# Rework of the conditioning prologue: PSUM bank assignment, the first hidden product, and the order of the splits feeding the first expert step

A Trainium2 kernel in raw Bass, reviewed for correctness before it was run.

## The reference

~~~python
import numpy as np
import jax
import jax.numpy as jnp
def _softmax(x, axis=-1):
    return jax.nn.softmax(x, axis=axis)
def _gelu(x):
    return jax.nn.gelu(x, approximate=True)
def _silu(x):
    return jax.nn.silu(x)
def _sigmoid(x):
    return jax.nn.sigmoid(x)
def _layernorm(x, axis=-1, eps=1e-05):
    m = jnp.mean(x, axis=axis, keepdims=True)
    v = jnp.var(x, axis=axis, keepdims=True)
    return (x - m) / jnp.sqrt(v + eps)
def _scatter_add(tgt, idx, src, axis=0):
    return tgt.at[idx].add(src)
def _segment_sum(src, seg, n):
    return jax.ops.segment_sum(src, seg, n)
kernel_name = 'mk_adaln_ffn_d2_seqx_r8_ef1dfe'
def setup_inputs(seed: int=0):
    np.random.seed(seed)
    _w = jnp.asarray
    def _rec_inputs():
        import jax
        import jax.numpy as jnp
        _rk = jax.random.key(seed)
        x = -0.0003929 + 0.9999 * jax.random.normal(jax.random.fold_in(_rk, 1), (8, 256, 128), jnp.float32)
        _lenS = 256 - jax.random.randint(jax.random.fold_in(_rk, 7), (8,), 0, max(1, 256 // 4) + 1, jnp.int32)
        _lenS2 = 256 - jax.random.randint(jax.random.fold_in(_rk, 8), (8,), 0, max(1, 256 // 4) + 1, jnp.int32)
        itok_B_0_7 = jax.random.randint(jax.random.fold_in(_rk, 11), (8,), 0, 8, jnp.int32)
        itok_B_0_3 = jax.random.randint(jax.random.fold_in(_rk, 12), (8,), 0, 4, jnp.int32)
        return (x, itok_B_0_7, itok_B_0_3)
    x, itok_B_0_7, itok_B_0_3 = _rec_inputs()
    def _L0_cond_setup():
        import jax, jax.numpy as jnp
        import numpy as np
        B, S, D, F = (32, 64, 128, 512)
        R_COMMON, R_DOMAIN, E = (16, 16, 8)
        ALPHA = 2.0
        def _expert_lora(x, expert_ids, Wa, Wb):
            Ab = Wa[expert_ids]
            Bb = Wb[expert_ids]
            low = jnp.einsum('bsd,brd->bsr', x, Ab)
            return ALPHA * jnp.einsum('bsr,bor->bso', low, Bb)
        key = jax.random.key(seed)
        ks = jax.random.split(key, 12)
        sd = lambda k, shape: jax.random.normal(k, shape, dtype=jnp.float32) * (1.0 / np.sqrt(shape[-1]))
        return {'hidden_states': jax.random.normal(ks[0], (B, S, D), dtype=jnp.float32), 'expert_ids': jax.random.randint(ks[1], (B,), 0, E, dtype=jnp.int32), 'wi': sd(ks[2], (F, D)), 'wo': sd(ks[3], (D, F)), 'common_wi_a': sd(ks[4], (R_COMMON, D)), 'common_wi_b': sd(ks[5], (F, R_COMMON)), 'common_wo_a': sd(ks[6], (R_COMMON, F)), 'common_wo_b': sd(ks[7], (D, R_COMMON)), 'experts_wi_a': sd(ks[8], (E, R_DOMAIN, D)), 'experts_wi_b': sd(ks[9], (F, R_DOMAIN)) * jnp.ones((E, 1, 1)) * 0.0 + sd(ks[9], (E, F, R_DOMAIN)), 'experts_wo_a': sd(ks[10], (E, R_DOMAIN, F)), 'experts_wo_b': sd(ks[11], (E, D, R_DOMAIN))}
    _L0_cond_all = _L0_cond_setup()
    _L0_cond_in = {k: v for k, v in _L0_cond_all.items() if k in ('wi', 'wo', 'common_wi_a', 'common_wi_b', 'common_wo_a', 'common_wo_b', 'experts_wi_a', 'experts_wi_b', 'experts_wo_a', 'experts_wo_b')}
    del _L0_cond_all
    def _L0_ffn_setup():
        import jax, jax.numpy as jnp
        import numpy as np
        B, S, H, F, E, R, TOPK = (4, 256, 128, 512, 4, 4, 2)
        def _more_forward(x, Wg, bg, W1, b1, W2, b2):
            b, s, h = x.shape
            cur = x
            for r in range(R):
                flat = cur.reshape(-1, h)
                logits = flat @ Wg[r] + bg[r]
                vals, idx = jax.lax.top_k(logits, TOPK)
                w = jax.nn.softmax(vals, axis=-1)
                cw = jnp.sum(jax.nn.one_hot(idx, E, dtype=flat.dtype) * w[..., None], axis=1)
                hmid = jax.nn.gelu(jnp.einsum('nh,ehf->enf', flat, W1) + b1[:, None, :])
                y = jnp.einsum('enf,efh->enh', hmid, W2) + b2[:, None, :]
                out = jnp.einsum('ne,enh->nh', cw, y)
                cur = cur + out.reshape(b, s, h)
            return cur
        key = jax.random.key(seed)
        ks = jax.random.split(key, 8)
        scale = 0.02
        return {'x': jax.random.normal(ks[0], (B, S, H), dtype=jnp.float32), 'Wg': jax.random.normal(ks[1], (R, H, E), dtype=jnp.float32) * scale, 'bg': jnp.zeros((R, E), dtype=jnp.float32), 'W1': jax.random.normal(ks[2], (E, H, F), dtype=jnp.float32) * scale, 'b1': jnp.zeros((E, F), dtype=jnp.float32), 'W2': jax.random.normal(ks[3], (E, F, H), dtype=jnp.float32) * scale, 'b2': jnp.zeros((E, H), dtype=jnp.float32)}
    _L0_ffn_all = _L0_ffn_setup()
    _L0_ffn_in = {k: v for k, v in _L0_ffn_all.items() if k in ('Wg', 'bg', 'W1', 'b1', 'W2', 'b2')}
    del _L0_ffn_all
    def _L1_cond_setup():
        import jax, jax.numpy as jnp
        import numpy as np
        D = 128
        RANK = 16
        ALPHA = 16.0
        SCALING = ALPHA / RANK
        N_LANG = 4
        B, S = (32, 256)
        key = jax.random.key(seed)
        k1, k2, k3, k4, k5 = jax.random.split(key, 5)
        x = jax.random.normal(k1, (B, S, D), dtype=jnp.float32)
        language_ids = jax.random.randint(k2, (B,), 0, N_LANG, dtype=jnp.int32)
        lora_A = jax.random.normal(k3, (N_LANG, RANK, D), dtype=jnp.float32) * 0.02
        lora_B = jax.random.normal(k4, (N_LANG, D, RANK), dtype=jnp.float32) * 0.02
        lang_embed = jax.random.normal(k5, (N_LANG, D), dtype=jnp.float32) * 0.02
        return {'x': x, 'language_ids': language_ids, 'lora_A': lora_A, 'lora_B': lora_B, 'lang_embed': lang_embed}
    _L1_cond_all = _L1_cond_setup()
    _L1_cond_in = {k: v for k, v in _L1_cond_all.items() if k in ('lora_A', 'lora_B', 'lang_embed')}
    del _L1_cond_all
    def _L1_ffn_setup():
        import jax, jax.numpy as jnp
        import numpy as np
        D_IN, D_HID = (128, 512)
        def _ternary(key, shape):
            return jax.random.randint(key, shape, -1, 2).astype(jnp.float32)
        def _tlin(x, w, s):
            return jnp.einsum('bsi,oi->bso', x, w) * s
        key = jax.random.key(seed)
        ks = jax.random.split(key, 12)
        inv = lambda fan: 1.0 / np.sqrt(fan).astype(np.float32)
        return {'x': jax.random.normal(ks[0], (4, 256, D_IN), dtype=jnp.float32), 'w1_w': _ternary(ks[1], (D_HID, D_IN)), 'w1_s': jax.random.uniform(ks[2], (D_HID,), dtype=jnp.float32) * inv(D_IN), 'w2_w': _ternary(ks[3], (D_HID, D_IN)), 'w2_s': jax.random.uniform(ks[4], (D_HID,), dtype=jnp.float32) * inv(D_IN), 'h1_w': _ternary(ks[5], (D_HID, D_HID)), 'h1_s': jax.random.uniform(ks[6], (D_HID,), dtype=jnp.float32) * inv(D_HID), 'h2_w': _ternary(ks[7], (D_HID, D_HID)), 'h2_s': jax.random.uniform(ks[8], (D_HID,), dtype=jnp.float32) * inv(D_HID), 'w3_w': _ternary(ks[9], (D_IN, D_HID)), 'w3_s': jax.random.uniform(ks[10], (D_IN,), dtype=jnp.float32) * inv(D_HID)}
    _L1_ffn_all = _L1_ffn_setup()
    _L1_ffn_in = {k: v for k, v in _L1_ffn_all.items() if k in ('w1_w', 'w1_s', 'w2_w', 'w2_s', 'h1_w', 'h1_s', 'h2_w', 'h2_s', 'w3_w', 'w3_s')}
    del _L1_ffn_all
    return {'x': x, 'itok_B_0_7': itok_B_0_7, 'itok_B_0_3': itok_B_0_3, 'L0_cond_wi': _L0_cond_in['wi'], 'L0_cond_wo': _L0_cond_in['wo'], 'L0_cond_common_wi_a': _L0_cond_in['common_wi_a'], 'L0_cond_common_wi_b': _L0_cond_in['common_wi_b'], 'L0_cond_common_wo_a': _L0_cond_in['common_wo_a'], 'L0_cond_common_wo_b': _L0_cond_in['common_wo_b'], 'L0_cond_experts_wi_a': _L0_cond_in['experts_wi_a'], 'L0_cond_experts_wi_b': _L0_cond_in['experts_wi_b'], 'L0_cond_experts_wo_a': _L0_cond_in['experts_wo_a'], 'L0_cond_experts_wo_b': _L0_cond_in['experts_wo_b'], 'L0_ffn_Wg': _L0_ffn_in['Wg'], 'L0_ffn_bg': _L0_ffn_in['bg'], 'L0_ffn_W1': _L0_ffn_in['W1'], 'L0_ffn_b1': _L0_ffn_in['b1'], 'L0_ffn_W2': _L0_ffn_in['W2'], 'L0_ffn_b2': _L0_ffn_in['b2'], 'L1_cond_lora_A': _L1_cond_in['lora_A'], 'L1_cond_lora_B': _L1_cond_in['lora_B'], 'L1_cond_lang_embed': _L1_cond_in['lang_embed'], 'L1_ffn_w1_w': _L1_ffn_in['w1_w'], 'L1_ffn_w1_s': _L1_ffn_in['w1_s'], 'L1_ffn_w2_w': _L1_ffn_in['w2_w'], 'L1_ffn_w2_s': _L1_ffn_in['w2_s'], 'L1_ffn_h1_w': _L1_ffn_in['h1_w'], 'L1_ffn_h1_s': _L1_ffn_in['h1_s'], 'L1_ffn_h2_w': _L1_ffn_in['h2_w'], 'L1_ffn_h2_s': _L1_ffn_in['h2_s'], 'L1_ffn_w3_w': _L1_ffn_in['w3_w'], 'L1_ffn_w3_s': _L1_ffn_in['w3_s']}
def reference(x, itok_B_0_7, itok_B_0_3, L0_cond_wi, L0_cond_wo, L0_cond_common_wi_a, L0_cond_common_wi_b, L0_cond_common_wo_a, L0_cond_common_wo_b, L0_cond_experts_wi_a, L0_cond_experts_wi_b, L0_cond_experts_wo_a, L0_cond_experts_wo_b, L0_ffn_Wg, L0_ffn_bg, L0_ffn_W1, L0_ffn_b1, L0_ffn_W2, L0_ffn_b2, L1_cond_lora_A, L1_cond_lora_B, L1_cond_lang_embed, L1_ffn_w1_w, L1_ffn_w1_s, L1_ffn_w2_w, L1_ffn_w2_s, L1_ffn_h1_w, L1_ffn_h1_s, L1_ffn_h2_w, L1_ffn_h2_s, L1_ffn_w3_w, L1_ffn_w3_s):
    import jax
    import jax.numpy as jnp
    def _L0_cond_ref(hidden_states, expert_ids, wi, wo, common_wi_a, common_wi_b, common_wo_a, common_wo_b, experts_wi_a, experts_wi_b, experts_wo_a, experts_wo_b):
        import jax, jax.numpy as jnp
        import numpy as np
        B, S, D, F = (32, 64, 128, 512)
        R_COMMON, R_DOMAIN, E = (16, 16, 8)
        ALPHA = 2.0
        def _expert_lora(x, expert_ids, Wa, Wb):
            Ab = Wa[expert_ids]
            Bb = Wb[expert_ids]
            low = jnp.einsum('bsd,brd->bsr', x, Ab)
            return ALPHA * jnp.einsum('bsr,bor->bso', low, Bb)
        x = hidden_states
        hidden_i = jnp.einsum('bsd,fd->bsf', x, wi)
        hidden_i += ALPHA * jnp.einsum('bsr,fr->bsf', jnp.einsum('bsd,rd->bsr', x, common_wi_a), common_wi_b)
        hidden_i += _expert_lora(x, expert_ids, experts_wi_a, experts_wi_b)
        hidden_i = jax.nn.relu(hidden_i)
        hidden_o = jnp.einsum('bsf,df->bsd', hidden_i, wo)
        hidden_o += ALPHA * jnp.einsum('bsr,dr->bsd', jnp.einsum('bsf,rf->bsr', hidden_i, common_wo_a), common_wo_b)
        hidden_o += _expert_lora(hidden_i, expert_ids, experts_wo_a, experts_wo_b)
        return hidden_o
    def _L0_ffn_ref(x, Wg, bg, W1, b1, W2, b2):
        import jax, jax.numpy as jnp
        import numpy as np
        B, S, H, F, E, R, TOPK = (4, 256, 128, 512, 4, 4, 2)
        def _more_forward(x, Wg, bg, W1, b1, W2, b2):
            b, s, h = x.shape
            cur = x
            for r in range(R):
                flat = cur.reshape(-1, h)
                logits = flat @ Wg[r] + bg[r]
                vals, idx = jax.lax.top_k(logits, TOPK)
                w = jax.nn.softmax(vals, axis=-1)
                cw = jnp.sum(jax.nn.one_hot(idx, E, dtype=flat.dtype) * w[..., None], axis=1)
                hmid = jax.nn.gelu(jnp.einsum('nh,ehf->enf', flat, W1) + b1[:, None, :])
                y = jnp.einsum('enf,efh->enh', hmid, W2) + b2[:, None, :]
                out = jnp.einsum('ne,enh->nh', cw, y)
                cur = cur + out.reshape(b, s, h)
            return cur
        return _more_forward(x, Wg, bg, W1, b1, W2, b2)
    def _L1_cond_ref(x, language_ids, lora_A, lora_B, lang_embed):
        import jax, jax.numpy as jnp
        import numpy as np
        D = 128
        RANK = 16
        ALPHA = 16.0
        SCALING = ALPHA / RANK
        N_LANG = 4
        B, S = (32, 256)
        A = lora_A[language_ids]
        Bm = lora_B[language_ids]
        emb = lang_embed[language_ids]
        t = jnp.einsum('bsd,brd->bsr', x, A)
        lora_out = jnp.einsum('bsr,bdr->bsd', t, Bm) * SCALING
        return lora_out + emb[:, None, :]
    def _L1_ffn_ref(x, w1_w, w1_s, w2_w, w2_s, h1_w, h1_s, h2_w, h2_s, w3_w, w3_s):
        import jax, jax.numpy as jnp
        import numpy as np
        D_IN, D_HID = (128, 512)
        def _ternary(key, shape):
            return jax.random.randint(key, shape, -1, 2).astype(jnp.float32)
        def _tlin(x, w, s):
            return jnp.einsum('bsi,oi->bso', x, w) * s
        h = jax.nn.silu(_tlin(x, w1_w, w1_s)) * _tlin(x, w2_w, w2_s)
        h = jax.nn.gelu(_tlin(h, h1_w, h1_s), approximate=False)
        h = jax.nn.gelu(_tlin(h, h2_w, h2_s), approximate=False)
        return _tlin(h, w3_w, w3_s)
    x = x + _L0_ffn_ref(_L0_cond_ref(x, itok_B_0_7, L0_cond_wi, L0_cond_wo, L0_cond_common_wi_a, L0_cond_common_wi_b, L0_cond_common_wo_a, L0_cond_common_wo_b, L0_cond_experts_wi_a, L0_cond_experts_wi_b, L0_cond_experts_wo_a, L0_cond_experts_wo_b), L0_ffn_Wg, L0_ffn_bg, L0_ffn_W1, L0_ffn_b1, L0_ffn_W2, L0_ffn_b2)
    x = x + _L1_ffn_ref(_L1_cond_ref(x, itok_B_0_3, L1_cond_lora_A, L1_cond_lora_B, L1_cond_lang_embed), L1_ffn_w1_w, L1_ffn_w1_s, L1_ffn_w2_w, L1_ffn_w2_s, L1_ffn_h1_w, L1_ffn_h1_s, L1_ffn_h2_w, L1_ffn_h2_s, L1_ffn_w3_w, L1_ffn_w3_s)
    return x
_drawn_inputs = setup_inputs
def setup_inputs(seed=0):
    import zlib
    import numpy as np
    out = dict(_drawn_inputs(seed))
    spreads = {'L0_ffn_bg': (0.0, 0.1), 'L0_ffn_b1': (0.0, 0.1), 'L0_ffn_b2': (0.0, 0.1)}
    factors = {}
    for name, (base, spread) in spreads.items():
        noise = np.random.default_rng([zlib.crc32(name.encode()), seed]).standard_normal(out[name].shape)
        drawn = base * np.exp(spread * noise) if base else spread * noise
        out[name] = jnp.asarray(drawn.astype(out[name].dtype))
    for name, factor in factors.items():
        out[name] = (out[name] * factor).astype(out[name].dtype)
    return out
~~~

## The kernel before

This version passed the check below.

Parts that the change does not touch are left out, as marked.

~~~python
from contextlib import ExitStack
import concourse.bass as bass
from concourse import mybir
ACT = mybir.ActivationFunctionType
ALU = mybir.AluOpType
AX_X = mybir.AxisListType.X
F32 = mybir.dt.float32
F32R = mybir.dt.float32r
I32 = mybir.dt.int32
P = 128
BATCHES, SEQ, D = 8, 256, 128
TOKENS = BATCHES * SEQ
CHUNK = 512
CHUNKS = TOKENS // CHUNK
PER_CHUNK = CHUNK // SEQ
F = 512
FC = F // P
RANK = 16
LORA_EXPERTS, LANGS = 8, 4
COND_ALPHA = 2.0
EXPERTS, ROUNDS = 4, 4
STEPS = CHUNKS * EXPERTS
SQ = 32
BLOCKS = CHUNK // SQ
AHEAD = 4
LORA_W = D + F
SCRATCH = 7
MERGE_GROUPS = (((0, 0), (1, 0)),
                ((0, 1), (1, 1)),
                ((2, 0), (3, 0)),
                ((2, 1), (3, 1)),
                ((4, 0), (5, 0), (4, 1)),
                ((6, 0), (7, 0), (5, 1)),
                ((6, 1), (7, 1)))
MERGED = tuple(m for group in MERGE_GROUPS for m in group)
MERGE_BANKS = (6, 7, 4, 5, 2, 3, 6, 7, 5, 6, 7, 5, 6, 7, 5, 6)
SUMS = ((0, 0), (1, 0), (0, 1), (1, 1), (2, 0), (3, 0), (2, 1), (3, 1), (4, 0), (4, 1), (5, 0), (7, 0), (6,
        0), (5, 1), (6, 1), (7, 1))
HIGHS = ((0, 0), (1, 0), (0, 1), (1, 1), (2, 0), (2, 1), (3, 1), (4, 0), (3, 0), (4, 1), (5, 0), (6, 0), (7,
         0), (5, 1), (6, 1), (7, 1))
LOWS = ((1, 0), (0, 1), (1, 1), (2, 0), (3, 0), (2, 1), (4, 0), (4, 1), (3, 1), (5, 0), (6, 0), (7, 0), (5,
        1), (6, 1), (7, 1))
MOE_ORDER = (0, 4, 1, 5, 2, 6, 3, 7)
FFN_PIECES = 3 + 2 * FC
WARM, KEEP_WARM = 13, 2
RING = 9
PREP = 3
PREP_AT = (2, 6, 10)
LATE = FFN_PIECES - PREP * (ROUNDS - 1)
MOE_PIECES = 2 * EXPERTS * F // F
V_B1, V_B2, V_S1, V_S2, V_H1, V_H2, V_S3, V_WG = 0, 16, 20, 24, 28, 32, 36, 37
V_N = V_WG + ROUNDS * EXPERTS
MERGES = 2 * BATCHES + 1
Y_COND = BATCHES
Y_MOE = Y_COND + ROUNDS * STEPS
ADD0 = 2
ADD_MOE = ADD0 + ROUNDS * STEPS
LO_MOE = 2 * ROUNDS * STEPS
Z_ALL = 2 * CHUNKS
GATE_OPS = 16
CONSTS = 5 + EXPERTS
GATE_HALF = 10
GATED, H1, H2, W3, PROJECT, MIXTURE = range(6)
FFN_UNITS = ([(GATED, 0, 0), (GATED, 0, 1), (MIXTURE, CHUNKS - 1, 0), (GATED, 0, 2), (GATED, 0, 3)]
# ... lines 65 to 71 left out
FFN_STAGES = ([(GATED, c) for c in range(CHUNKS - 1)] + [(PROJECT, CHUNKS - 1), (GATED, CHUNKS - 1)]
              + [(H1, c) for c in range(CHUNKS)] + [(H2, 0)]
              + [u for c in range(1, CHUNKS) for u in [(H2, c), (W3, c - 1)]] + [(W3, CHUNKS - 1)])
LAST_STAGE = (H2, CHUNKS - 1)
SLOTS = 5
# ... lines 77 to 80 left out
def adaln_ffn(nc, x_t, batch_ids, cond_base, lora_all, lang_lora, lang_embed,
              moe_w, vecs, gate_bias, ffn_w, out_t):
    ctx = ExitStack()
    with ctx:
        def sb(name, shape, dt):
            return ctx.enter_context(nc.sbuf_tensor(name, shape, dt))
        def sem(name):
            return ctx.enter_context(nc.semaphore(name))
# ... lines 89 to 129 left out
        lang_dram = nc.dram_tensor("lang_dram", [P, LANGS, D], F32).ap()
        cw_dram = nc.dram_tensor("cw_dram", [2, EXPERTS * CHUNK], F32).ap()
        base = cur[:, CHUNKS - 2:CHUNKS, :]
        lora = stage[:, 0:4 * LORA_W].rearrange("p (h n) -> p h n", h=4)
        lang_raw = stage[:, 4 * LORA_W:4 * LORA_W + 8 * D].rearrange("p (b n) -> p b n", n=2 * D)
        lang_f = lang_raw[0:RANK, 0:LANGS, :]
        picked = [fifth[:].rearrange("p (b d) -> p b d", d=D), each_lang[:].rearrange("p (b d) -> p b d", d=D)]
        mer_hi = ffn_hi[:, 0:2 * AHEAD, :].rearrange("p (b m) f -> p b m f", m=2)
        mer_lo = ffn_lo[:, 0:2 * AHEAD, :].rearrange("p (b m) f -> p b m f", m=2)
        moe_raw = cw_all[:].rearrange("p s e t -> p s (e t)")
        silu = stage[:, 0:FC * CHUNK].rearrange("p (f t) -> p f t", t=CHUNK)
        ffn_raw = stage[:].rearrange("p (i f) -> p i f", f=F)
        bank = ctx.enter_context(nc.psum_tensor("bank", [P, 8, CHUNK], F32))
        COND, SPARE, GATE, LAST = 4, 6, 7, 3
        x_in = [sem(f"x_in{c}") for c in range(CHUNKS)]
        ids_in, lang_in, small_in = (sem(n) for n in ("ids_in", "lang_in", "small_in"))
        lang_free, lang_hi_done, lang_lo_done = (sem(n) for n in ("lang_free", "lang_hi_done", "lang_lo_done"))
        emb_in, lang_stored, lang_picked = (sem(n) for n in ("emb_in", "lang_stored", "lang_picked"))
        base_in = [sem(f"base_in{i}") for i in range(2)]
        lora_in = [sem(f"lora_in{b}") for b in range(BATCHES)]
        first_out_in = [sem(f"first_out_in{b}") for b in range(2)]
        moe_in = [sem(f"moe_in{i}") for i in range(4)]
        ffn_in = [sem(f"ffn_in{i}") for i in range(2)]
        const_done = sem("const_done")
        x0_hi = sem("x0_hi")
        x0_split = [sem(f"x0_split{c}") for c in range(CHUNKS)]
        merge_done = sem("merge_done")
        merge_free = sem("merge_free")
        mer_hi_done, mer_lo_done, first_lo_done = (sem(n) for n in ("mer_hi_done", "mer_lo_done", "first_lo_done"))
        moe_hi_done, moe_lo_done = sem("moe_hi_done"), sem("moe_lo_done")
        cond_h_done = sem("cond_h_done")
        relu_hi, relu_lo = sem("relu_hi"), sem("relu_lo")
        cond_cur, cond_xhi = sem("cond_cur"), sem("cond_xhi")
        h_done = sem("h_done")
        g_done = sem("g_done")
        hi_done, lo_done = sem("hi_done"), sem("lo_done")
        y_done = sem("y_done")
        prod_done = sem("prod_done")
        add_done = sem("add_done")
        res_done = sem("res_done")
        xhi_done, xs_done = sem("xhi_done"), sem("xs_done")
# ... lines 171 to 184 left out
        def lora_rows(b, kind):
            first = 2 * RANK * (2 * (b % 2) + kind)
            return slice(first, first + 2 * RANK)
        def merged(b, kind):
            j = SUMS.index((b, kind)) % SCRATCH
            if j < 2:
# ... lines 191 to 231 left out
        LANG = gate_bank(1)
# ... lines 233 to 257 left out
        def store_out(queue, c, t):
            queue.dma_start(out_t[:, c * CHUNK:(c + 1) * CHUNK][:, t], x0[:, c, t]).then_inc(out_done, 16)
        def batch_cols(b):
            return slice(SEQ * (b % PER_CHUNK), SEQ * (b % PER_CHUNK) + SEQ)
        @block.sync
        def _(sp):
# ... lines 264 to 304 left out
            for slot in range(2):
                store_gate(slot, slot + 1, None, 16 * slot + 16)
                sp.wait_ge(moe_lo_done, max(MOE_ORDER.index(EXPERTS * slot + e) for e in range(EXPERTS)) + 1)
                broadcast_gate(slot)
                if slot == 0:
                    sp.wait_ge(lang_stored, 16)
                    sp.wait_ge(mer_lo_done, len(LOWS))
                    for b in range(BATCHES):
                        pick_lang(b)
            with sp.Fori(1, ROUNDS * CHUNKS // 2) as pair:
# ... lines 315 to 317 left out
                for slot, (turned, stored, gated) in enumerate(counts):
                    store_gate(slot, turned, read, stored)
                    sp.wait_ge(add_done, gated)
                    broadcast_gate(slot)
            for c in range(CHUNKS - 1):
# ... lines 323 to 326 left out
        def _(pool):
# ... lines 328 to 334 left out
            pool.affine_select(out=upper[:], in_=upper[:], compare_op=ALU.is_gt, fill=0.0, base=0,
                               pattern=[[-1, EXPERTS], [1, EXPERTS]], channel_multiplier=0).then_inc(const_done, 1)
            def merged_low(b, kind):
                pool.wait_ge(mer_hi_done, HIGHS.index((b, kind)) + 1)
                pool.tensor_tensor(mer_lo[:, b % AHEAD, kind, :], merged(b, kind),
                                   mer_hi[:, b % AHEAD, kind, :].bitcast(F32), ALU.subtract).then_inc(mer_lo_done, 1)
            def x0_low(c):
                pool.wait_ge(x0_hi, c + 1)
                pool.tensor_tensor(xlo[:, c, :], x0[:, c, :], xhi[:, c, :].bitcast(F32), ALU.subtract)\
                    .then_inc(x0_split[c], 1)
            def moe_low(i):
                piece = slice((i % EXPERTS) * F, (i % EXPERTS + 1) * F)
                pool.wait_ge(moe_hi_done, MOE_ORDER.index(i) + 1)
                pool.tensor_tensor(moe_lo[:, i // EXPERTS, piece], moe_raw[:, i // EXPERTS, piece],
                                   moe_hi[:, i // EXPERTS, piece].bitcast(F32), ALU.subtract)\
                    .then_inc(moe_lo_done, 1)
            merged_low(1, 0)
            merged_low(0, 1)
            x0_low(1)
            merged_low(1, 1)
            merged_low(2, 0)
            merged_low(3, 0)
            merged_low(2, 1)
            merged_low(4, 0)
            merged_low(4, 1)
            merged_low(3, 1)
            merged_low(5, 0)
            moe_low(0)
            merged_low(6, 0)
            merged_low(7, 0)
            merged_low(5, 1)
            merged_low(6, 1)
            moe_low(4)
            merged_low(7, 1)
            moe_low(1)
            moe_low(5)
# ... lines 371 to 374 left out
            def lang_low(half):
                pool.wait_ge(lang_hi_done, half + 1)
                pool.tensor_tensor(lang_lo[:, 4 * half:4 * half + 4, :], picked[half],
                                   lang_hi[:, 4 * half:4 * half + 4, :].bitcast(F32), ALU.subtract)\
                    .then_inc(lang_lo_done, 1)
            def mixture_add(rnd, s, last):
                n, c, e = STEPS * rnd + s, s // EXPERTS, s % EXPERTS
                if e == EXPERTS - 1:
                    return
                if last and s < 2:
                    lang_low(s)
                pool.wait_ge(prod_done, n + 1)
                pool.wait_ge(add_done, ADD0 + n)
                if last and e == 0:
                    pool.tensor_tensor(cur[:, c, :], cur[:, c, :], x0[:, c, :], ALU.add).then_inc(res_done, 1)
                    pool.wait_ge(res_done, c + 1)
                pool.tensor_tensor(cur[:, c, :], cur[:, c, :], prod[:, s % 2, :], ALU.add).then_inc(add_done, 1)
            pool.wait_ge(xs_done, CHUNKS)
            for i in range(2):
                pool.memset(prod[:, i, 0:1], 0.0).then_inc(add_done, 1)
            pool.wait_ge(merge_done, MERGES)
            pool.wait_ge(mer_lo_done, len(LOWS))
            pool.wait_ge(first_lo_done, 1)
            pool.wait_ge(cw_ready[0], 16)
            pool.dma_start(ffn_raw, ffn_w[:, 0:RING, :]).then_inc(ffn_in[0], 16)
            with pool.Fori(0, ROUNDS - 1) as rnd:
                for s in range(STEPS):
                    mixture_add(rnd, s, False)
            pool.wait_ge(ffn_lo_done, LATE)
            pool.dma_start(ffn_raw[:, 0:LATE, :], ffn_w[:, RING:FFN_PIECES, :]).then_inc(ffn_in[1], 16)
            for s in range(STEPS):
                mixture_add(ROUNDS - 1, s, True)
                if s == PREP_AT[LATE - 1] + 1:
                    pool.wait_ge(low_max_done, FFN_PIECES + 1)
                    pool.partition_all_reduce(low_any[:], low_row[:], P, bass.bass_isa.ReduceOp.max).then_inc(low_any_done, 1)
            for c in range(CHUNKS):
# ... lines 411 to 415 left out
                if c == 0:
                    pool.wait_ge(xhi_done, CHUNKS * ROUNDS)
                    pool.tensor_tensor(xlo[:, CHUNKS - 1, :], cur[:, CHUNKS - 1, :],
                                       xhi[:, CHUNKS - 1, :].bitcast(F32), ALU.subtract).then_inc(xs_done, 1)
        @block.tensor
        def _(pe):
# ... lines 422 to 427 left out
            def merge_group(j):
# ... lines 429 to 436 left out
                for b in sorted({b for b, kind in group}):
                    pe.wait_ge(first_out_in[b] if j == 1 else lora_in[b], 16)
                for fc in range(FC):
                    for i, (b, kind) in enumerate(group):
                        factors, at = lora[lora_rows(b, kind), b // 2, :], merge_bank(first + i)
                        if kind == 0 and fc == 0:
                            pe.matmul(bank[:, at, :], factors[:, 0:D], factors[:, D:D + F],
                                      start=True, stop=True).then_inc(merge_done, 1)
                        elif kind == 1:
                            mm = pe.matmul(bank[:, at, fc * D:(fc + 1) * D], factors[:, fc * P:(fc + 1) * P],
                                           factors[:, F:F + D], start=True, stop=True)
                            if fc == FC - 1:
                                mm.then_inc(merge_done, 1)
                    if last:
                        mm = pe.matmul(bank[:, LANG, fc * D:(fc + 1) * D], lang_f[:, fc, 0:D], lang_f[:, fc, D:2 * D],
                                       start=True, stop=True)
                        if fc == LANGS - 1:
                            mm.then_inc(merge_done, 1)
            def first_logits(c):
                if c == 0:
                    pe.wait_ge(wg_done, 1)
                pe.wait_ge(xs_done, c + 1)
                pe.wait_ge(merge_free, summed_in(gate_bank(c), len(MERGED)))
                if gate_bank(c) == LANG:
                    pe.wait_ge(lang_free, 1)
                logits(c, gate_bank(c))
            def cond_hidden(b):
                if b == 0:
                    pe.wait_ge(first_lo_done, 1)
                else:
                    pe.wait_ge(mer_lo_done, LOWS.index((b, 0)) + 1)
                pe.wait_ge(x0_split[b // PER_CHUNK], 1)
                if b < 2:
                    free = max(summed_in(2 * b + i, len(MERGED)) for i in range(2))
                    if free:
                        pe.wait_ge(merge_free, free)
                else:
                    pe.wait_ge(relu_lo, b - 1)
                cols = batch_cols(b)
                for f in range(FC):
                    w = slice(f * P, (f + 1) * P)
                    mm = product(bank[:, 2 * (b % 2) + f // 2, (f % 2) * SEQ:(f % 2 + 1) * SEQ],
                                 mer_hi[:, b % AHEAD, 0, w], mer_lo[:, b % AHEAD, 0, w],
                                 xhi[:, b // PER_CHUNK, cols], xlo[:, b // PER_CHUNK, cols], True, True)
                mm.then_inc(cond_h_done, 1)
            def cond_out(b):
                c = b // PER_CHUNK
                pe.wait_ge(mer_lo_done, LOWS.index((b, 1)) + 1)
                pe.wait_ge(relu_lo, b + 1)
                if b == 0:
                    pe.wait_ge(merge_free, summed_in(COND, len(MERGED)))
                elif b % PER_CHUNK == 0:
                    pe.wait_ge(xs_done, c)
                for fc in range(FC):
                    w = slice(fc * D, (fc + 1) * D)
                    r = slice((fc % 2) * SEQ, (fc % 2 + 1) * SEQ)
                    mm = product(bank[:, COND, batch_cols(b)], mer_hi[:, b % AHEAD, 1, w], mer_lo[:, b % AHEAD, 1, w],
                                 hid_hi[:, b % 2, fc // 2, r], hid_lo[:, b % 2, fc // 2, r], fc == 0, fc == FC - 1)
                mm.then_inc(y_done, 1)
            def warm(count):
                for i in range(count):
                    pe.matmul(bank[:, 0, 0:P], blank[:], blank[:], start=True, stop=True)
            def logits(c, at):
                pe.matmul(bank[0:SQ, at, :], wg_now[:], xhi[:, c, :], start=True, stop=False)
                pe.matmul(bank[0:SQ, at, :], wg_now[:], xlo[:, c, :], start=False, stop=True).then_inc(logit_done, 1)
            def expert_in(n, s, rnd, pieces=range(FC)):
                c, e = s // EXPERTS, s % EXPERTS
                if e == 0:
                    pe.wait_ge(xs_done, CHUNKS * rnd + c + 1)
                for f in pieces:
# ... lines 507 to 509 left out
                    if f == 0 and 0 < s < EXPERTS and not isinstance(rnd, int):
                        pe.wait_ge(moe_lo_done, MOE_ORDER.index(e) + 1)
                    if s != 0 or not isinstance(rnd, int) or rnd:
                        pe.wait_ge(g_done, FC * n + f - 3)
                    w = slice(e * F + f * P, e * F + (f + 1) * P)
                    product(bank[:, f, :], moe_hi[:, 0, w], moe_lo[:, 0, w], xhi[:, c, :], xlo[:, c, :],
                            True, True).then_inc(h_done, 1)
            def expert_out(n, s):
                e = s % EXPERTS
                if isinstance(n, int) or s >= 2:
                    pe.wait_ge(prod_done, n - 1)
                else:
                    pe.wait_ge(add_done, n + 1)
                if s < EXPERTS and not isinstance(n, int):
                    pe.wait_ge(moe_lo_done, MOE_ORDER.index(EXPERTS + e) + 1)
                for fc in range(FC):
                    if fc % 2 == 0:
                        pe.wait_ge(lo_done, 2 * n + fc // 2 + 1)
                    w = slice(e * F + fc * D, e * F + (fc + 1) * D)
                    mm = product(bank[:, 4 + s % 2, :], moe_hi[:, 1, w], moe_lo[:, 1, w],
                                 hid_hi[:, s % 2, fc, :], hid_lo[:, s % 2, fc, :], fc == 0, fc == FC - 1)
                mm.then_inc(y_done, 1)
            def project(c):
                pe.wait_ge(xs_done, CHUNKS * ROUNDS + c + 1)
# ... lines 534 to 538 left out
                else:
                    pe.wait_ge(unit_done, FC * (c - 1) + LAST // 2 + 1)
                for j in range(PER_CHUNK):
                    b, t = PER_CHUNK * c + j, slice(j * SEQ, (j + 1) * SEQ)
                    mm = product(bank[:, project_bank(c, j), t], lang_hi[:, b, :], lang_lo[:, b, :], xhi[:, c, t], xlo[:, c, t],
                                 True, True)
                mm.then_inc(proj_done, 1)
            def round_steps(rnd, last):
                for s in range(STEPS):
# ... lines 548 to 564 left out
                    if last and s == STEPS - 2:
                        pe.wait_ge(low_any_done, 1)
                        pe.reg_load(inexact, low_any[0:1, 0:1].bitcast(I32))
                    expert_out(n, s)
            inexact = pe.alloc_register("inexact")
            pe.wait_ge(const_done, 1)
            warm(WARM)
            merge_group(0)
            merge_group(1)
            warm(KEEP_WARM)
            merge_group(2)
            merge_group(3)
            cond_hidden(0)
            cond_hidden(1)
            merge_group(4)
            cond_out(0)
            cond_hidden(2)
            merge_group(5)
            cond_out(1)
            cond_hidden(3)
            cond_hidden(4)
            merge_group(6)
            cond_out(2)
            cond_out(3)
            first_logits(0)
            cond_hidden(5)
            cond_hidden(6)
            cond_out(4)
# ... lines 593 to 604 left out
            def gated(c, f, w_lo):
# ... lines 606 to 615 left out
                else:
                    if f == 0:
                        pe.wait_ge(evac_done, Z_ALL)
                    pe.wait_ge(unit_done, FC * c if f == 0 else FC * c - 1 if f == 1 else FC * c + f - 1)
                w = slice(f * P, (f + 1) * P)
                product(bank[:, at, :], ffn_hi[:, 0, w], w_lo and ffn_lo[:, 0, w], xhi[:, c, :], xlo[:, c, :], True, True)
                if c == 0 and f == 3:
                    pe.wait_ge(prod_done, ROUNDS * STEPS)
                product(bank[:, at + 1, :], ffn_hi[:, 1, w], w_lo and ffn_lo[:, 1, w], xhi[:, c, :], xlo[:, c, :],
                        True, True).then_inc(gated_done, 1)
            def contract(out, piece, w, t, w_lo, part=slice(0, CHUNK)):
                for i in range(FC):
# ... lines 628 to 673 left out
        def _(act):
            def merged_high(b, kind):
                act.wait_ge(merge_free, SUMS.index((b, kind)) + 1)
                if b >= AHEAD:
                    act.wait_ge(cond_h_done if kind == 0 else y_done, b - AHEAD + 1)
                act.activation(mer_hi[:, b % AHEAD, kind, :], merged(b, kind), ACT.Copy).then_inc(mer_hi_done, 1)
            def lang_copy():
                act.wait_ge(merge_done, MERGES)
# ... lines 682 to 693 left out
            def hidden_high(n, s, pr):
                act.wait_ge(g_done, FC * n + 2 * pr + 2)
                act.activation(hid_hi[:, s % 2, 2 * pr:2 * pr + 2, :], act_out[:, pr, :, :], ACT.Copy)\
                   .then_inc(hi_done, 1)
            def first_gelu(f):
                if f == 0:
                    act.wait_ge(small_in, 32)
                if f >= FC - 2:
                    act.wait_ge(mer_lo_done, max(LOWS.index(m) for m in SUMS[SCRATCH + 1 - f::SCRATCH]) + 1)
                gelu(0, 0, f)
            def first_high(pr):
                if pr == 0:
                    act.wait_ge(y_done, Y_COND)
# ... lines 707 to 724 left out
            def round_steps(rnd, last):
                for s in range(STEPS):
# ... lines 727 to 738 left out
                    if s in PREP_AT[:LATE if last else PREP]:
                        i = PREP_AT.index(s)
                        act.wait_ge(ffn_in[1 if last else 0], 16)
                        act.activation(weight_piece(ffn_hi, rnd, i), raw_piece(rnd, i, last), ACT.Copy)\
                           .then_inc(ffn_hi_done, 1)
            def relu_high(b):
                act.wait_ge(cond_h_done, b + 1)
                if b >= 2:
                    act.wait_ge(y_done, b - 1)
                act.activation(hid_hi[:, b % 2, 0:2, :], bank[:, 2 * (b % 2):2 * (b % 2) + 2, :], ACT.Relu)\
                   .then_inc(relu_hi, 1)
            def x0_high(c):
                act.wait_ge(x_in[c], 16)
                act.activation(xhi[:, c, :], x0[:, c, :], ACT.Copy).then_inc(x0_hi, 1)
            def conditioned_high(c):
                act.wait_ge(y_done, PER_CHUNK * (c + 1))
                act.activation(xhi[:, c, :], bank[:, COND, :], ACT.Copy).then_inc(cond_xhi, 1)
            def conditioned_copy(c):
                if c >= CHUNKS - 2:
                    act.wait_ge(merge_free, 2 * BATCHES)
                act.activation(cur[:, c, :], bank[:, COND, :], ACT.Copy).then_inc(cond_cur, 1)
            def moe_high(i):
                piece = slice((i % EXPERTS) * F, (i % EXPERTS + 1) * F)
# ... lines 762 to 777 left out
            x0_high(1)
            relu_high(0)
            merged_high(2, 0)
            merged_high(2, 1)
            merged_high(3, 1)
            relu_high(1)
            merged_high(4, 0)
            merged_high(3, 0)
            x0_high(2)
            relu_high(2)
            merged_high(4, 1)
            conditioned_high(0)
            x0_high(3)
            conditioned_copy(0)
            moe_high(0)
            relu_high(3)
            merged_high(5, 0)
            moe_high(4)
            merged_high(6, 0)
            merged_high(7, 0)
            relu_high(4)
            conditioned_high(1)
            conditioned_copy(1)
            merged_high(5, 1)
            merged_high(6, 1)
            relu_high(5)
# ... lines 804 to 808 left out
            relu_high(6)
            conditioned_high(2)
            conditioned_copy(2)
            relu_high(7)
            first_gelu(0)
            moe_high(6)
            tanh_gate(0)
            first_gelu(1)
            moe_high(3)
            first_gelu(2)
            moe_high(7)
            first_high(0)
            conditioned_high(3)
            conditioned_copy(3)
            first_gelu(3)
            first_high(1)
            with act.Fori(0, ROUNDS - 1) as rnd:
                round_steps(rnd, False)
            round_steps(ROUNDS - 1, True)
            def high(t, pr, done, count):
                if pr == 0 and t < 2:
                    act.wait_ge(y_done, Y_MOE - 1 + t)
                act.wait_ge(done, count)
                act.activation(l1_hi(t)[:, 2 * pr:2 * pr + 2, :], unsplit(t)[:, 2 * pr:2 * pr + 2, :],
                               ACT.Copy)\
                   .then_inc(hi_done, 1)
            for kind, c in FFN_STAGES:
                if kind == PROJECT:
# ... lines 837 to 874 left out
        @block.vector
        def _(dve):
            def x0_low(c):
                dve.wait_ge(x0_hi, c + 1)
                dve.tensor_tensor(xlo[:, c, :], x0[:, c, :], xhi[:, c, :].bitcast(F32), ALU.subtract)\
                   .then_inc(x0_split[c], 1)
            def merged_sum(b, kind):
                i = SUMS.index((b, kind))
                if i == min(SUMS.index((a, kind)) for a in range(BATCHES)):
                    dve.wait_ge(base_in[kind], 16)
                dve.wait_ge(merge_done, MERGED.index((b, kind)) + 1)
                if i >= SCRATCH:
                    if SUMS[i - SCRATCH] in LOWS:
                        dve.wait_ge(mer_lo_done, LOWS.index(SUMS[i - SCRATCH]) + 1)
                    else:
                        dve.wait_ge(first_lo_done, 1)
                dve.scalar_tensor_tensor(merged(b, kind), bank[:, merge_bank(MERGED.index((b, kind))), :], COND_ALPHA,
                                         base[:, kind, :], ALU.mult, ALU.add).then_inc(merge_free, 1)
            def first_low():
                dve.wait_ge(mer_hi_done, HIGHS.index((0, 0)) + 1)
                dve.tensor_tensor(mer_lo[:, 0, 0, :], merged(0, 0), mer_hi[:, 0, 0, :].bitcast(F32), ALU.subtract)\
                   .then_inc(first_lo_done, 1)
            def conditioned_low(c):
                dve.wait_ge(cond_xhi, c + 1)
                dve.wait_ge(cond_cur, c + 1)
                dve.tensor_tensor(xlo[:, c, :], bank[:, COND, :], xhi[:, c, :].bitcast(F32), ALU.subtract)\
                   .then_inc(xs_done, 1)
            def gate_logits(c, rnd):
                q = CHUNKS * rnd + c
                at = GATE_OPS * q
                dve.wait_ge(logit_done, q + 1)
                dve.transpose(turned[:].rearrange("p t r -> p (t r)"), bank[0:SQ, gate_bank(c), :]).then_inc(gate_step, 1)
                dve.wait_ge(gate_step, at + 1)
                dve.tensor_reduce(gate_logit(c), turned[:, :, 0:2 * EXPERTS].rearrange("p t (k e) -> p t e k", k=2),
# ... lines 909 to 914 left out
            def gate_order(c, rnd):
# ... lines 916 to 926 left out
                dve.tensor_tensor(below[:], gate_logit(c), top[:].unsqueeze(2).to_broadcast([SQ, BLOCKS, EXPERTS]),
                                  ALU.subtract).then_inc(gate_step, 1)
                dve.wait_ge(gate_step, at + 7)
                dve.tensor_reduce(gate_wins(c), gate_beats(c), AX_X, ALU.add).then_inc(gate_step, 1)
                dve.tensor_reduce(losses[:], gate_beats(c).rearrange("p t i j -> p t j i"), AX_X, ALU.add)                   .then_inc(gate_step, 1)
            def gate_choice(c, rnd):
                at = GATE_OPS * (CHUNKS * rnd + c) + GATE_HALF
                dve.wait_ge(gate_step, at)
                dve.tensor_tensor(gate_wins(c), gate_wins(c), losses[:], ALU.subtract).then_inc(gate_step, 1)
                dve.wait_ge(gate_step, at + 1)
                dve.tensor_tensor(gate_chosen(c), gate_wins(c), need[:].unsqueeze(1).to_broadcast([SQ, BLOCKS, EXPERTS]),
# ... lines 938 to 948 left out
            def gate_weights(c, rnd, first=False):
# ... lines 950 to 956 left out
                dve.transpose(cw_row[:], cw_tok[:].rearrange("p t r -> p (t r)")).then_inc(cw_turned, 1)
            def hidden_low(n, s, pairs=range(2)):
                for pr in pairs:
                    dve.wait_ge(hi_done, 2 * n + pr + 1)
# ... lines 961 to 963 left out
            def mixture_sum(rnd, s):
# ... lines 965 to 967 left out
                dve.wait_ge(y_done, Y_COND + n + 1)
                dve.wait_ge(add_done, n + 1)
                dve.scalar_tensor_tensor(prod[:, s % 2, :], bank[:, 4 + s % 2, :], vec[:, V_B2 + e:V_B2 + e + 1],
                                         cw_all[:, c % 2, e, :], ALU.add, ALU.mult).then_inc(prod_done, 1)
                if e == EXPERTS - 1:
                    dve.wait_ge(prod_done, n + 1)
                    dve.wait_ge(add_done, ADD0 + n)
                    dve.tensor_tensor(cur[:, c, :], cur[:, c, :], prod[:, s % 2, :], ALU.add).then_inc(add_done, 1)
            def round_steps(rnd, last):
                for s in range(STEPS):
# ... lines 978 to 1005 left out
            def weight_low(rnd, i, last):
                p = PREP * rnd + i
                dve.wait_ge(ffn_hi_done, p + 1)
                dve.tensor_tensor(weight_piece(ffn_lo, rnd, i), raw_piece(rnd, i, last),
                                  weight_piece(ffn_hi, rnd, i).bitcast(F32), ALU.subtract).then_inc(ffn_lo_done, 1)
                dve.wait_ge(ffn_lo_done, p + 1)
                dve.tensor_reduce(low_max[:, bass.ds(p, 1)], weight_piece(ffn_lo, rnd, i).bitcast(F32), AX_X, ALU.max,
                                  apply_absolute_value=True).then_inc(low_max_done, 1)
            def cur_high(rnd, c):
                dve.wait_ge(add_done, ADD0 + STEPS * rnd + EXPERTS * c + EXPERTS)
                dve.tensor_copy(xhi[:, c, :], cur[:, c, :]).then_inc(xhi_done, 1)
            def split_cur(rnd, c):
                cur_high(rnd, c)
# ... lines 1019 to 1021 left out
            def project_low(c):
                for j in range(PER_CHUNK):
                    b, t = PER_CHUNK * c + j, slice(j * SEQ, (j + 1) * SEQ)
                    dve.wait_ge(z_hi, b + 1 if c == CHUNKS - 1 else PER_CHUNK * c + PER_CHUNK)
                    dve.scalar_tensor_tensor(xlo[:, c, t], bank[:, project_bank(c, j), t], emb[:, b:b + 1],
                                             xhi[:, c, t].bitcast(F32), ALU.add, ALU.subtract).then_inc(evac_done, 1)
            def split_gate():
                dve.wait_ge(const_done, 2)
# ... lines 1030 to 1035 left out
                dve.tensor_tensor(wg[:, :, EXPERTS:2 * EXPERTS], wg_raw[:, :, 0:EXPERTS],
                                  wg[:, :, 0:EXPERTS].bitcast(F32), ALU.subtract).then_inc(wg_step, 1)
                dve.wait_ge(wg_step, 3)
                dve.tensor_copy(wg_now[:], wg[:, 0, :]).then_inc(wg_done, 1)
            def relu_low(b):
                dve.wait_ge(relu_hi, b + 1)
                dve.scalar_tensor_tensor(hid_lo[:, b % 2, 0:2, :], bank[:, 2 * (b % 2):2 * (b % 2) + 2, :], 0.0,
                                         hid_hi[:, b % 2, 0:2, :].bitcast(F32), ALU.max, ALU.subtract)\
                   .then_inc(relu_lo, 1)
            split_gate()
            x0_low(0)
            merged_sum(0, 0)
            merged_sum(1, 0)
            first_low()
            merged_sum(0, 1)
            merged_sum(1, 1)
            merged_sum(2, 0)
            merged_sum(3, 0)
            merged_sum(2, 1)
            merged_sum(3, 1)
            relu_low(0)
            merged_sum(4, 0)
            merged_sum(4, 1)
            merged_sum(5, 0)
            relu_low(1)
            x0_low(2)
            relu_low(2)
            merged_sum(7, 0)
            merged_sum(6, 0)
            merged_sum(5, 1)
            x0_low(3)
            conditioned_low(0)
            relu_low(3)
            merged_sum(6, 1)
            merged_sum(7, 1)
            relu_low(4)
            conditioned_low(1)
            gate_logits(0, 0)
            relu_low(5)
            gate_order(0, 0)
            relu_low(6)
            gate_choice(0, 0)
            conditioned_low(2)
            gate_gap(0, 0)
            relu_low(7)
            gate_logits(1, 0)
            gate_weights(0, 0, True)
            gate_order(1, 0)
            gate_choice(1, 0)
            gate_gap(1, 0)
            hidden_low(0, 0, (0,))
            conditioned_low(3)
            hidden_low(0, 0, (1,))
            with dve.Fori(0, ROUNDS - 1) as rnd:
                round_steps(rnd, False)
            round_steps(ROUNDS - 1, True)
            def stage_low(t, pr):
                dve.wait_ge(hi_done, LO_MOE + 2 * t + pr + 1)
                dve.tensor_tensor(l1_lo(t)[:, 2 * pr:2 * pr + 2, :], unsplit(t)[:, 2 * pr:2 * pr + 2, :],
                                  l1_hi(t)[:, 2 * pr:2 * pr + 2, :].bitcast(F32), ALU.subtract)\
                   .then_inc(low_done[pr], 1)
            for kind, c in FFN_STAGES:
                if kind == PROJECT:
                    project_low(c)
                elif kind == W3:
# ... lines 1101 to 1104 left out
                else:
# ... lines 1106 to 1124 left out
                    elif (kind, c) == LAST_STAGE:
                        stage_low(t, 0)
                        for o in range(2, FC):
                            dve.wait_ge(hi_done, LO_MOE + 2 * t + o)
                            dve.tensor_tensor(l1_lo(t)[:, o, :], unsplit(t)[:, o, :], l1_hi(t)[:, o, :].bitcast(F32),
                                              ALU.subtract).then_inc(low_done[1], 1)
                    else:
                        for pr in range(2):
                            stage_low(t, pr)
def kernel(**inputs):
# ... lines 1135 to 1138 left out
    def down(w):
        return w.T.reshape(-1, P, w.shape[0]).transpose(1, 0, 2)
    def cols(v):
        return v.reshape(-1, P).T
    def factors(ia, ib, oa, ob):
# ... lines 1144 to 1167 left out
    args = [nc.dram_tensor(k, v.shape, mybir.dt.from_np(v.dtype), kind="ExternalInput").ap()
            for k, v in arrays.items()]
    out = nc.dram_tensor("out_t", (P, TOKENS), F32, kind="ExternalOutput").ap()
# ... lines 1171 to 1174 left out
~~~

## The change

The change shortens the prologue before the expert rounds. It moves the conditioning output to bank 5 and re-deals the merge banks, so that the second hidden product needs fewer merges finished and the first expert output, in bank 4, need not wait for the last conditioned chunk. The first hidden product runs in three passes, so it can start on the high parts before the low parts exist. The low part of the first merged weight moves from VectorE to GpSimd, and several ScalarE and VectorE steps are reordered to release the first expert output earlier.

~~~diff
--- before.py
+++ after.py
@@ -32,18 +32,18 @@
                 ((4, 0), (5, 0), (4, 1)),
                 ((6, 0), (7, 0), (5, 1)),
                 ((6, 1), (7, 1)))
 MERGED = tuple(m for group in MERGE_GROUPS for m in group)
-MERGE_BANKS = (6, 7, 4, 5, 2, 3, 6, 7, 5, 6, 7, 5, 6, 7, 5, 6)
+MERGE_BANKS = (6, 7, 2, 3, 5, 4, 6, 7, 4, 6, 7, 4, 6, 7, 4, 6)
 SUMS = ((0, 0), (1, 0), (0, 1), (1, 1), (2, 0), (3, 0), (2, 1), (3, 1), (4, 0), (4, 1), (5, 0), (7, 0), (6,
         0), (5, 1), (6, 1), (7, 1))
 HIGHS = ((0, 0), (1, 0), (0, 1), (1, 1), (2, 0), (2, 1), (3, 1), (4, 0), (3, 0), (4, 1), (5, 0), (6, 0), (7,
          0), (5, 1), (6, 1), (7, 1))
-LOWS = ((1, 0), (0, 1), (1, 1), (2, 0), (3, 0), (2, 1), (4, 0), (4, 1), (3, 1), (5, 0), (6, 0), (7, 0), (5,
+LOWS = ((0, 0), (1, 0), (0, 1), (2, 0), (1, 1), (3, 0), (2, 1), (4, 0), (4, 1), (3, 1), (5, 0), (6, 0), (7, 0), (5,
         1), (6, 1), (7, 1))
 MOE_ORDER = (0, 4, 1, 5, 2, 6, 3, 7)
 FFN_PIECES = 3 + 2 * FC
-WARM, KEEP_WARM = 13, 2
+WARM, KEEP_WARM = 12, 2
 RING = 9
 PREP = 3
 PREP_AT = (2, 6, 10)
 LATE = FFN_PIECES - PREP * (ROUNDS - 1)
@@ -139,9 +139,9 @@
         moe_raw = cw_all[:].rearrange("p s e t -> p s (e t)")
         silu = stage[:, 0:FC * CHUNK].rearrange("p (f t) -> p f t", t=CHUNK)
         ffn_raw = stage[:].rearrange("p (i f) -> p i f", f=F)
         bank = ctx.enter_context(nc.psum_tensor("bank", [P, 8, CHUNK], F32))
-        COND, SPARE, GATE, LAST = 4, 6, 7, 3
+        COND, SPARE, GATE, LAST = 5, 6, 7, 3
         x_in = [sem(f"x_in{c}") for c in range(CHUNKS)]
         ids_in, lang_in, small_in = (sem(n) for n in ("ids_in", "lang_in", "small_in"))
         lang_free, lang_hi_done, lang_lo_done = (sem(n) for n in ("lang_free", "lang_hi_done", "lang_lo_done"))
         emb_in, lang_stored, lang_picked = (sem(n) for n in ("emb_in", "lang_stored", "lang_picked"))
@@ -154,9 +154,9 @@
         x0_hi = sem("x0_hi")
         x0_split = [sem(f"x0_split{c}") for c in range(CHUNKS)]
         merge_done = sem("merge_done")
         merge_free = sem("merge_free")
-        mer_hi_done, mer_lo_done, first_lo_done = (sem(n) for n in ("mer_hi_done", "mer_lo_done", "first_lo_done"))
+        mer_hi_done, mer_lo_done = sem("mer_hi_done"), sem("mer_lo_done")
         moe_hi_done, moe_lo_done = sem("moe_hi_done"), sem("moe_lo_done")
         cond_h_done = sem("cond_h_done")
         relu_hi, relu_lo = sem("relu_hi"), sem("relu_lo")
         cond_cur, cond_xhi = sem("cond_cur"), sem("cond_xhi")
@@ -347,13 +347,14 @@
                 pool.wait_ge(moe_hi_done, MOE_ORDER.index(i) + 1)
                 pool.tensor_tensor(moe_lo[:, i // EXPERTS, piece], moe_raw[:, i // EXPERTS, piece],
                                    moe_hi[:, i // EXPERTS, piece].bitcast(F32), ALU.subtract)\
                     .then_inc(moe_lo_done, 1)
+            merged_low(0, 0)
             merged_low(1, 0)
             merged_low(0, 1)
             x0_low(1)
+            merged_low(2, 0)
             merged_low(1, 1)
-            merged_low(2, 0)
             merged_low(3, 0)
             merged_low(2, 1)
             merged_low(4, 0)
             merged_low(4, 1)
@@ -388,14 +389,13 @@
                 if last and e == 0:
                     pool.tensor_tensor(cur[:, c, :], cur[:, c, :], x0[:, c, :], ALU.add).then_inc(res_done, 1)
                     pool.wait_ge(res_done, c + 1)
                 pool.tensor_tensor(cur[:, c, :], cur[:, c, :], prod[:, s % 2, :], ALU.add).then_inc(add_done, 1)
+            pool.memset(prod[:, 0, 0:1], 0.0).then_inc(add_done, 1)
             pool.wait_ge(xs_done, CHUNKS)
-            for i in range(2):
-                pool.memset(prod[:, i, 0:1], 0.0).then_inc(add_done, 1)
+            pool.memset(prod[:, 1, 0:1], 0.0).then_inc(add_done, 1)
             pool.wait_ge(merge_done, MERGES)
             pool.wait_ge(mer_lo_done, len(LOWS))
-            pool.wait_ge(first_lo_done, 1)
             pool.wait_ge(cw_ready[0], 16)
             pool.dma_start(ffn_raw, ffn_w[:, 0:RING, :]).then_inc(ffn_in[0], 16)
             with pool.Fori(0, ROUNDS - 1) as rnd:
                 for s in range(STEPS):
@@ -459,13 +459,23 @@
                 pe.wait_ge(merge_free, summed_in(gate_bank(c), len(MERGED)))
                 if gate_bank(c) == LANG:
                     pe.wait_ge(lang_free, 1)
                 logits(c, gate_bank(c))
+            def first_hidden():
+                hi, lo, cols = mer_hi[:, 0, 0, :], mer_lo[:, 0, 0, :], batch_cols(0)
+                pe.wait_ge(mer_hi_done, HIGHS.index((0, 0)) + 1)
+                for weights, x in ((hi, xhi), (hi, xlo), (lo, xhi)):
+                    if x is xlo:
+                        pe.wait_ge(x0_split[0], 1)
+                    if weights is lo:
+                        pe.wait_ge(mer_lo_done, LOWS.index((0, 0)) + 1)
+                    for f in range(FC):
+                        mm = pe.matmul(bank[:, f // 2, (f % 2) * SEQ:(f % 2 + 1) * SEQ], weights[:, f * P:(f + 1) * P],
+                                       x[:, 0, cols], start=weights is hi and x is xhi and f % 2 == 0,
+                                       stop=weights is lo, skip_group_check=True)
+                mm.then_inc(cond_h_done, 1)
             def cond_hidden(b):
-                if b == 0:
-                    pe.wait_ge(first_lo_done, 1)
-                else:
-                    pe.wait_ge(mer_lo_done, LOWS.index((b, 0)) + 1)
+                pe.wait_ge(mer_lo_done, LOWS.index((b, 0)) + 1)
                 pe.wait_ge(x0_split[b // PER_CHUNK], 1)
                 if b < 2:
                     free = max(summed_in(2 * b + i, len(MERGED)) for i in range(2))
                     if free:
@@ -573,9 +583,9 @@
             merge_group(1)
             warm(KEEP_WARM)
             merge_group(2)
             merge_group(3)
-            cond_hidden(0)
+            first_hidden()
             cond_hidden(1)
             merge_group(4)
             cond_out(0)
             cond_hidden(2)
@@ -786,10 +796,10 @@
             x0_high(2)
             relu_high(2)
             merged_high(4, 1)
             conditioned_high(0)
+            conditioned_copy(0)
             x0_high(3)
-            conditioned_copy(0)
             moe_high(0)
             relu_high(3)
             merged_high(5, 0)
             moe_high(4)
@@ -817,12 +827,12 @@
             moe_high(3)
             first_gelu(2)
             moe_high(7)
             first_high(0)
+            first_gelu(3)
+            first_high(1)
             conditioned_high(3)
             conditioned_copy(3)
-            first_gelu(3)
-            first_high(1)
             with act.Fori(0, ROUNDS - 1) as rnd:
                 round_steps(rnd, False)
             round_steps(ROUNDS - 1, True)
             def high(t, pr, done, count):
@@ -883,18 +893,11 @@
                 if i == min(SUMS.index((a, kind)) for a in range(BATCHES)):
                     dve.wait_ge(base_in[kind], 16)
                 dve.wait_ge(merge_done, MERGED.index((b, kind)) + 1)
                 if i >= SCRATCH:
-                    if SUMS[i - SCRATCH] in LOWS:
-                        dve.wait_ge(mer_lo_done, LOWS.index(SUMS[i - SCRATCH]) + 1)
-                    else:
-                        dve.wait_ge(first_lo_done, 1)
+                    dve.wait_ge(mer_lo_done, LOWS.index(SUMS[i - SCRATCH]) + 1)
                 dve.scalar_tensor_tensor(merged(b, kind), bank[:, merge_bank(MERGED.index((b, kind))), :], COND_ALPHA,
                                          base[:, kind, :], ALU.mult, ALU.add).then_inc(merge_free, 1)
-            def first_low():
-                dve.wait_ge(mer_hi_done, HIGHS.index((0, 0)) + 1)
-                dve.tensor_tensor(mer_lo[:, 0, 0, :], merged(0, 0), mer_hi[:, 0, 0, :].bitcast(F32), ALU.subtract)\
-                   .then_inc(first_lo_done, 1)
             def conditioned_low(c):
                 dve.wait_ge(cond_xhi, c + 1)
                 dve.wait_ge(cond_cur, c + 1)
                 dve.tensor_tensor(xlo[:, c, :], bank[:, COND, :], xhi[:, c, :].bitcast(F32), ALU.subtract)\
@@ -1045,9 +1048,8 @@
             split_gate()
             x0_low(0)
             merged_sum(0, 0)
             merged_sum(1, 0)
-            first_low()
             merged_sum(0, 1)
             merged_sum(1, 1)
             merged_sum(2, 0)
             merged_sum(3, 0)
@@ -1062,11 +1064,11 @@
             relu_low(2)
             merged_sum(7, 0)
             merged_sum(6, 0)
             merged_sum(5, 1)
-            x0_low(3)
             conditioned_low(0)
             relu_low(3)
+            x0_low(3)
             merged_sum(6, 1)
             merged_sum(7, 1)
             relu_low(4)
             conditioned_low(1)
@@ -1080,13 +1082,13 @@
             relu_low(7)
             gate_logits(1, 0)
             gate_weights(0, 0, True)
             gate_order(1, 0)
+            hidden_low(0, 0, (0,))
             gate_choice(1, 0)
+            hidden_low(0, 0, (1,))
+            conditioned_low(3)
             gate_gap(1, 0)
-            hidden_low(0, 0, (0,))
-            conditioned_low(3)
-            hidden_low(0, 0, (1,))
             with dve.Fori(0, ROUNDS - 1) as rnd:
                 round_steps(rnd, False)
             round_steps(ROUNDS - 1, True)
             def stage_low(t, pr):
~~~

## The check

The check is the build for the chip, then a run in the instruction-level simulator with its race detector on. The run must end, and the outputs must be finite and agree with the reference within bounds. The ways it can end:

A. it passes
B. a data race: two accesses to the same memory (SBUF, PSUM or DRAM) that nothing orders, a PSUM bank conflict among them
C. a semaphore race: a wait that different increments can meet, or an increment or clear that is not ordered with a wait and can change what the wait sees
D. deadlock or hang: instructions wait on each other for ever, whether the build finds the cycle, the simulator stops, or the run times out
E. NaN or inf turns up in an output or on the way
F. wrong values: finite, but they differ from the reference by more than the check allows
G. a read of memory that was never written or still holds another tile's data, or an access out of bounds
H. the build refuses the kernel: no space, an operand or instruction that the hardware rules do not allow, or a check of the builder such as low-precision accumulation
I. the chip stops the program with an error

## The review, before the run

**Bank 5 (COND).** In `MERGE_BANKS` only (2,0), MERGED index 4, uses bank 5. Its SUMS index is 4, so `cond_out(0)` should wait `merge_free >= 5`. Later chunks wait `xs_done >= c`, and `conditioned_low` increments that only after `cond_xhi` and `cond_cur`. The next writer is `expert_out` at s=1, which waits `add_done >= 2`. The second memset follows `pool.wait_ge(xs_done, CHUNKS)`, so all three readers of chunk 3 are finished.

**Bank 4.** It holds (3,0), (4,0), (6,0), (6,1), with predecessor counts 6, 9 and 13. Of the two memsets, `expert_out(0)` now waits only for the early one. The last reader is `merged_sum(6,1)`. `cond_out` of batches 6 and 7 waits `mer_lo_done` 15 and 16, which goes back through `mer_hi_done` to `merge_free`, so PE is ordered after that sum.

**Banks 2, 3, 6, 7.** (0,1) and (1,1) sit in 2 and 3, and `cond_hidden(1)` waits `merge_free >= 4`. Groups 4 and 5 use 4, 6, 7. Group 6 uses 4 and 6, and LANG must be 7, because the old group 6 already had (7,1) in bank 6.

**`first_hidden`.** Start is set only for f=0 and f=2, on the first pass. The Trainium skill's PSUM page says a starting matmul clears the written bits of its whole 2 KiB bank, so f=1 and f=3 overwrite, and later passes add. Nothing else runs in banks 0 and 1 meanwhile. All four pieces end with `stop`.

The first pass reads `xhi` with no direct wait on `x0_hi`. `mer_hi_done >= 1` needs `merge_free >= 1`. VectorE gives that in `merged_sum(0, 0)`, queued after `x0_low(0)`, which waits `x0_hi >= 1`. So the read is ordered. `xlo` waits `x0_split[0]` and the low weights wait `mer_lo_done >= 1`.

**Counts.** LOWS now has 16 entries and matches the GpSimd call order, including (2,0) before (1,1). VectorE's sums match SUMS. Scratch reuse: (3,1) waits 1, (5,0) waits 5, (6,1) waits 10, (7,1) waits 8; each covers the previous occupant. `mer_lo` slot (0,0) is rewritten by (4,0), whose high part waits `cond_h_done >= 1`. The visible uses of `first_lo_done` are all removed.

**Deadlock.** `merged_low(2,0)` needs `relu_high(0)`, hence `first_hidden`, which needs only the first low. Group 4 needs `merge_free` 8, group 5 needs 11, group 6 needs 13; VectorE reaches each without the group that waits. `x0_low(3)` after `relu_low(3)` is needed only by batches 6 and 7.

`hidden_low(0,0,(1,))` before `conditioned_low(3)` needs `first_high(1)`, hence `expert_in` piece 3, which waits for `xs_done >= 1`, not 4. GpSimd's wait for `xs_done` 4 follows the memset that frees `expert_out(0)`.

**`add_done` and `prod`.** Both memsets remain in GpSimd order, so the total is still ADD0 = 2, and `mixture_sum(0)` waits 1. `prod` may be merge scratch; the mapping is left out. The early memset then follows reads by ScalarE, covered by `mer_hi_done`, and by GpSimd itself. The last `moe_low` waits for `moe_high(7)`, queued after `first_gelu(2)`, which waits `mer_lo_done >= 14`. If slots 0 and 1 were `prod`, (6,1) would be the 15th low, leaving program order unless PE's order closes it.

**Numerics.** The same three products are summed, perhaps in another order. Only a near tie in the routing could notice.

The least trusted place is the early memset of `prod[:, 0, 0:1]`, followed by any use of `COND` in lines left out.

Chances: A 78%, B 8%, C 2%, D 4%, E 1%, F 3%, G 1%, H 2%, I 1%.

Forecast: A

## The result

The version passed the check. It also gave the right result on a Trainium2 chip.

## Why

No failed try or run with a part left out is shown; the version before also passed. What follows is read from the code, and each "slip" below was not run.

**Bank 5 and the two memsets.** This is the riskiest pair of edits, because the early memset is safe only once the conditioned output has left bank 4. `expert_out` writes `bank[:, 4 + s % 2, :]`, so n=0 writes bank 4 and n=1 writes bank 5. In the rolled loop it waits `pe.wait_ge(add_done, n + 1)` for s < 2, so n=0 needs one memset and n=1 needs two.

With `COND` at 5, n=1 is the first step to overwrite the conditioned output. The second memset still follows `pool.wait_ge(xs_done, CHUNKS)`. The fourth `xs_done` comes from `conditioned_low(3)`, which itself waits for `cond_xhi` and `cond_cur`, so all three readers of chunk 3 are done. Had `COND` stayed 4 with the first memset moved up, `add_done` would no longer hold n=0 back from overwriting a bank still being read.

**Bank 4.** It now holds the merges (3,0), (4,0), (6,0) and (6,1). The last read is `merged_sum(6, 1)`. `cond_out(6)` waits `mer_lo_done` 15, which goes back through `merged_low(6, 1)` and `merged_high(6, 1)` to `merge_free` 15. That sum is therefore finished before `cond_out(6)`. That `expert_out(0)` comes after `cond_out(6)` on PE rests partly on lines left out.

**The early write to `prod`.** The storage of the merge scratch is left out. The last reader of every scratch slot is a `merged_low` on GpSimd, and each of them waits for the ScalarE read through `mer_hi_done`. All sixteen stand before the memset in GpSimd's code. `mixture_sum` at n=0 waits `add_done` 1 before writing `prod`. Other aliases of `prod` cannot be read here.

**The three-pass product.** Two column halves share each of banks 0 and 1. `start` holds only when `f % 2 == 0` in the first pass. By the Trainium skill's "PSUM — Partial Sum Buffer", a starting matmul clears the written bits of the whole bank. So f=1 and f=3 overwrite on clear bits, and later passes add. A start on every f would have made the later f=1 start clear the bits of f=0. Its second pass would then overwrite the high-by-high product, giving finite wrong values.

**Reads in that product.** No wait names `x0_hi`. The order comes from VectorE: `x0_low(0)` waits `x0_hi` 1 and stands before `merged_sum(0, 0)`. That sum gives `merge_free` 1, then `merged_high` gives `mer_hi_done` 1, which PE awaits. The increment of `cond_h_done` sits on the last matmul of the third pass, so `relu_high(0)` sees the full sum.

**Counts.** `LOWS` has 16 entries and equals GpSimd's call order, with (2,0) before (1,1). Scratch waits are (3,1): 1, (5,0): 5, (6,1): 10, (7,1): 8. Had (0,0) been added to GpSimd's calls without the swap of (1,1) and (2,0), a count of 4 would have stood for (1,1) and not for (2,0).

**Reordered splits.** `hidden_low(0, 0, (1,))` stands before `conditioned_low(3)` on VectorE and needs `first_high(1)`. On ScalarE `first_high(1)` stands before `conditioned_high(3)`. No cycle forms in the lines shown.

Not settled by the text: `summed_in`, `gate_bank`, the waits of `merge_group`, and the rest of the PE prologue. The pass shows only that they fit.

## On a chip

The version gave the right result on a Trainium2 chip, so the use of the written bits in banks 0 and 1 held there; the Trainium skill's PSUM page reports that bank-wide clearing as measured on silicon. A simulator pass alone would leave open engine timing, and one chip run does not show every interleaving. For the orders traced above this rests on the code's waits, and for lines left out on nothing shown.

## The review in hindsight

The forecast was right. The deciding step was pairing `COND` with the waits on `add_done`: "The next writer is `expert_out` at s=1, which waits `add_done >= 2`", with the second memset still behind `xs_done` 4. The second was the start flags of `first_hidden`, worked out per bank half.

One count is loose. The review says "group 6 needs 13" although it had just placed LANG in bank 7, and the last group also writes `bank[:, LANG, ...]`. The last merge in bank 7 is (5,1), whose `SUMS` index is 13, so the need is `merge_free` 14. The conclusion stands, since nothing shown that `merged_sum(5, 1)` waits for, directly or through VectorE's order, comes from group 6.

The doubt over the early `prod` memset was already narrowed in the review: every `merged_low` stands before it on GpSimd and waits for the ScalarE read, so no scratch reader on another engine is left uncovered. What stays open is the order of the last lows and the memset on GpSimd itself, and any alias of `prod` in lines left out.

## What to carry to other kernels

When an accumulator moves to another PSUM bank, find which later step is now the first to overwrite it, and check that the semaphore value releasing that step still comes after the last reader. When several accumulation groups on the same partitions hold disjoint columns of one bank and their passes interleave, let only the first matmul there start, because a start clears the written bits of the whole bank on the quadrants it writes. When a list of operations gives the semaphore counts, compare it entry by entry with the order in which the engine issues them.
